# A change to a kernel

A Trainium2 kernel in raw Bass. Each change is traced through the code before it is run; then its result is given, and at the end why.

## The inputs

The reference program's inputs, by name, type and shape:

~~~text
L0_attn_x: float32 [4, 512, 128]
L0_attn_W: float32 [32, 128]
L0_attn_b: float32 [32]
L0_ffn_U1: float32 [128, 32]
L0_ffn_V1: float32 [32, 512]
L0_ffn_b1: float32 [512]
L0_ffn_U2: float32 [512, 32]
L0_ffn_V2: float32 [32, 128]
L0_ffn_b2: float32 [128]
L0_c: float32 [4, 128]
L0_wmod: float32 [128, 768]
L1_attn_Wa: float32 [128, 128]
L1_attn_ba: float32 [128]
L1_attn_Wb: float32 [128, 128]
L1_attn_bb: float32 [128]
L1_attn_Wc: float32 [128, 128]
L1_attn_bc: float32 [128]
L1_ffn_r1_w: float32 [64, 134]
L1_ffn_r1_b: float32 [64]
L1_ffn_r2_w: float32 [32, 64]
L1_ffn_w_up: float32 [32, 512, 128]
L1_ffn_w_down: float32 [32, 128, 256]
L1_ffn_a_up: float32 [16, 256, 128]
L1_ffn_a_down: float32 [16, 128, 128]
L1_c: float32 [4, 128]
L1_wmod: float32 [128, 768]
L2_attn_Wq: float32 [128, 1024]
L2_attn_Wk: float32 [128, 1024]
L2_attn_Wv: float32 [128, 1024]
L2_attn_Wo: float32 [1024, 128]
L2_attn_bo: float32 [128]
L2_ffn_W_r: float32 [128, 128]
L2_ffn_W_k: float32 [128, 128]
L2_ffn_W_v: float32 [128, 128]
L2_ffn_mu_r: float32 [128]
L2_ffn_mu_k: float32 [128]
L2_c: float32 [4, 128]
L2_wmod: float32 [128, 768]
L3_attn_wq: float32 [1024, 128]
L3_attn_wk: float32 [256, 128]
L3_attn_wv: float32 [256, 128]
L3_attn_wo: float32 [128, 1024]
L3_attn_q_norm_w: float32 [64]
L3_attn_k_norm_w: float32 [64]
L3_ffn_wqkv: float32 [2, 128, 1536]
L3_ffn_q_scale: float32 [2, 64]
L3_ffn_k_scale: float32 [2, 64]
L3_ffn_wo: float32 [2, 512, 128]
L3_ffn_ln_g: float32 [2, 128]
L3_ffn_ln_b: float32 [2, 128]
L3_ffn_w1: float32 [2, 128, 682]
L3_ffn_b1: float32 [2, 682]
L3_ffn_w2: float32 [2, 341, 128]
L3_ffn_b2: float32 [2, 128]
L3_c: float32 [4, 128]
L3_wmod: float32 [128, 768]
~~~

## The kernel

This version passes the check below. Parts that the changes do not touch are left out, as marked.

~~~python
from contextlib import ExitStack
import numpy as np
import concourse.bass as bass
from concourse import mybir
F32 = mybir.dt.float32
U32 = mybir.dt.uint32
ALU = mybir.AluOpType
ACT = mybir.ActivationFunctionType
AX_X = mybir.AxisListType.X
C = 128
B = 4
T = 512
# ... lines 13 to 22 left out
E = 32
CAP = int(1.25 * N / E)
# ... lines 25 to 32 left out
HID = int(C * 4 * 2 / 3)
VEC = {}
for _name, _n in (("ffn0_b1", 4), ("ffn0_b2", 1), ("scan_ba", 1), ("scan_bb", 1), ("scan_bc", 1),
# ... lines 36 to 39 left out
    VEC[_name] = (sum(n for _, n in VEC.values()), _n)
NVEC = sum(n for _, n in VEC.values())
def adaln_blocks(nc, d, out):
    ctx = ExitStack()
    with ctx:
# ... lines 45 to 54 left out
        def sem(name):
            if name not in sems:
                sems[name] = ctx.enter_context(nc.semaphore(name))
            return sems[name]
        pair = ctx.enter_context(nc.psum_tensor("pair", [128, 2, 512], F32))
        bank = [pair[:, i, :] for i in range(2)]
# ... lines 61 to 90 left out
        att_mask = sb("att_mask", [128, T])
# ... lines 92 to 116 left out
        def hh(b, lo, n):
            return h[:, b, PAD + lo:PAD + lo + n]
# ... lines 119 to 139 left out
        def ln_centred(pe, k, b):
# ... lines 141 to 147 left out
            if n >= 3:
                pe.wait_ge(sem("ln_normed"), n if 24 <= n < 28 else n - 1 if n >= 30 else n - 2)
# ... lines 150 to 157 left out
        def ln_pe(pe, k, before=None, behind_two=None, behind=None):
            def centred(b):
                if before:
                    before(b)
# ... lines 162 to 177 left out
        def ln_root(act, k, b):
# ... lines 179 to 182 left out
            nc.scalar.activation(ln_log[:, n % 2, :], bank[1 if n >= 28 else 3][:, :], ACT.Ln,
                                 bias=eps_col[:, 0:1]).then_inc(sem("ln_log"), 1)
            act.wait_ge(sem("ln_log"), n + 1)
            if n >= 2:
                act.wait_ge(sem("ln_normed"), n - 1)
            nc.scalar.activation(ln_rstd[:, n % 2, :], ln_log[:, n % 2, :], ACT.Exp, scale=-0.5) \
# ... lines 189 to 198 left out
        def ln_normed(dve, k, b):
# ... lines 200 to 203 left out
            nc.vector.tensor_tensor(ln_norm[:, n % 2, :], ln_bank(n), ln_rstd[:, n % 2, :],
                                    ALU.mult).then_inc(sem("ln_normed"), 1)
        def ln_dve(dve, k, ahead=None):
            for b in range(B):
                if ahead:
                    ahead(b)
                ln_normed(dve, k, b)
        def ln_scaled(pool, k, b):
# ... lines 212 to 214 left out
            pool.wait_ge(sem("ln_normed"), n + 1)
            dst = conv_h[:, T * b:T * b + T] if k == 0 else mlp_in[b] if k >= 8 else hb(b)
            scale, bias = (scale1(k, b), shift(k, b)) if k < 8 else (v("ln_g", k - 8), v("ln_b", k - 8))
            nc.gpsimd.tensor_scalar(dst, ln_norm[:, n % 2, :], scale, bias, ALU.mult, ALU.add) \
# ... lines 219 to 232 left out
        def mod_dve(dve, bank_at, lo, hi):
            raw = bank_at[:, 24 * lo:24 * hi].rearrange("p (l i j b) -> p l i j b", i=2, j=3, b=B)
            into = mod[:, lo:hi, :, :].rearrange("p l (i j) b -> p l i j b", j=3)
            above, below = gate_above[:, lo:hi, :, :], gate_below[:, lo:hi, :, :]
            for l in range(hi - lo):
# ... lines 238 to 240 left out
            for l in range(hi - lo):
# ... lines 242 to 245 left out
            for l in range(hi - lo):
# ... lines 247 to 250 left out
            for l in range(hi - lo):
# ... lines 252 to 269 left out
        def conv_pe(pe):
# ... lines 271 to 277 left out
            pe.wait_ge(sem("ln_normed"), 4)
# ... lines 279 to 295 left out
        def htok_act(act, b, base, source):
            act.wait_ge(sem("htok_raw"), base + b + 1)
            nc.scalar.activation(htok[:, TB * b:TB * b + TB, :],
                                 source[:, :].rearrange("p (i c) -> p i c", i=TB), ACT.Copy) \
              .then_inc(sem("htok_ready"), 1)
        def conv_act(act):
            act.wait_ge(sem("conv_shifted"), 1)
            nc.scalar.activation(logit[:, :, :], logit[:, :, :], ACT.Exp).then_inc(sem("conv_exp"), 1)
# ... lines 304 to 306 left out
            for b in range(B):
                act.wait_ge(sem("conv_band"), 2 * b + 2)
                nc.scalar.activation(bank[4 + b][:, :], zeros[:, :], ACT.Copy).then_inc(sem("pv_zeroed"), 1)
# ... lines 310 to 347 left out
        def lr_pe(pe):
# ... lines 349 to 352 left out
            def up(b):
# ... lines 354 to 356 left out
                for f in range(FB):
                    lo = 32 * f
                    pe.matmul(bank[4 + f][:, :], lr_v1[lo:lo + 32, :], lr_p[lo:lo + 32, b, :],
# ... lines 360 to 379 left out
            pe.wait_ge(sem("ln_normed"), 8)
# ... lines 381 to 387 left out
        def lr_act(act):
            for b in range(B):
                if b >= 2:
                    act.wait_ge(sem("lr_q_raw"), b - 1)
                for f in range(FB):
                    act.wait_ge(sem("up_raw"), FB * b + f + 1)
                    nc.scalar.activation(lr_h[:, b % 2, f, :], bank[4 + f][:, :], ACT.Gelu_apprx_tanh,
                                         bias=v("ffn0_b1", f)).then_inc(sem("up_acted"), 1)
# ... lines 396 to 429 left out
        def scan_pe(pe):
            pe.wait_ge(sem("ln_normed"), 12)
# ... lines 432 to 438 left out
        def scan_act(act):
            for b in range(B):
                if b >= 2:
                    act.wait_ge(sem("x_ready"), 8 + b - 1)
                for i, (dst, f, bias) in enumerate(((scan_a, ACT.Sigmoid, "scan_ba"), (scan_b, ACT.Tanh, "scan_bb"),
                                                    (scan_c, ACT.Sigmoid, "scan_bc"))):
                    act.wait_ge(sem("scan_raw"), 3 * b + i + 1)
                    nc.scalar.activation(dst[:, b % 2, :], scan_banks(b)[i][:, :], f, bias=v(bias)) \
# ... lines 447 to 483 left out
        score = tmp_sb("score", [128, 4, B, E])
# ... lines 485 to 507 left out
        row = tmp_sb("row", [CAP, E])
# ... lines 509 to 534 left out
        def moe_pe(pe):
            pe.wait_ge(sem("moe_loaded"), 112)
            pe.wait_ge(sem("ln_normed"), 16)
# ... lines 538 to 564 left out
            for g in range(4):
                last = pe.transpose(bank[5][:, 128 * g:128 * g + 128],
                                    score[:, g, :, :].rearrange("p j e -> p (j e)"), ident[:, :])
# ... lines 568 to 637 left out
        def moe_act_engine(act):
# ... lines 639 to 644 left out
            for b in range(B):
                act.wait_ge(sem("moe_hid_raw"), b + 1)
                nc.scalar.activation(r_hid[:, b, :], bank[b][0:64, :], ACT.Gelu, bias=v("r1_b")[0:64, :]) \
                  .then_inc(sem("moe_hid_ready"), 1)
            act.wait_ge(sem("moe_shifted"), 1)
            nc.scalar.activation(prob[:, :, :], prob[:, :, :], ACT.Exp).then_inc(sem("moe_acted_on"), 1)
            nc.scalar.preload_act_table(ACT.Silu)
            def turned(g):
                act.wait_ge(sem("xgT_raw"), g + 1)
                nc.scalar.activation(xgT[:, g % 4, :], bank[6 + g % 2][:, 256:256 + 2 * CAP], ACT.Copy) \
# ... lines 655 to 678 left out
        def moe_dve(dve):
# ... lines 680 to 716 left out
            nc.vector.tensor_tensor(score[:, :, :, :].rearrange("p g j e -> p j g e"),
# ... lines 718 to 785 left out
            L(nc.vector.tensor_copy(row[:, :], bank[0][0:CAP, 0:E]))
            L(nc.vector.tensor_tensor(row[:, :], row[:, :], bank[0][0:CAP, E:2 * E], ALU.add))
            nc.vector.tensor_copy(row_from[:, :], row[:, :]).then_inc(sem("moe_rows"), 1)
            L(nc.vector.tensor_scalar(row_none[:, :], row[:, :], 0.0, 4.0 * N, ALU.is_equal, ALU.mult))
            L(nc.vector.tensor_tensor(row[:, :], row[:, :], row_none[:, :], ALU.add))
            nc.vector.tensor_copy(row_to[:, :], row[:, :]).then_inc(sem("moe_rows"), 1)
# ... lines 792 to 838 left out
            sp.wait_ge(sem("htok_ready"), 2 * B)
            for k in range(2):
                sp.dma_start(rows_of(htok_dram, k, 0, TILES), htok[:, :, :]).then_inc(sem("moe_zeroed"), 16)
            sp.wait_ge(sem("moe_best"), 1)
            for j in range(B):
                sp.dma_start(cand[:, j, 0:CAP], best[E * j:E * j + E, :]).then_inc(sem("moe_spread"), 16)
            for u in range(2, 4):
                sp.dma_start(moe_w[u][:, :], d["moe_w"][u, :, :]).then_inc(sem(f"moe_w_loaded{u}"), 16)
            for g in range(4, G):
                sp.wait_ge(sem("moe_y"), g - 3)
                sp.dma_start(moe_w[g % 4][:, :], d["moe_w"][g, :, :]).then_inc(sem(f"moe_w_loaded{g % 4}"), 16)
            for i in range(4):
                sp.wait_ge(sem(f"moe_stored{i}"), 32 * (G // 4))
            for b in range(B):
                for k in range(2):
                    sp.dma_start(y_tok[:, k, TB * b:TB * b + TB, :], rows_of(y_dram, k, TB * b, TB)) \
                      .then_inc(sem(f"rows_loaded{b}"), 16)
        def moe_near_pool(pool):
            pool.wait_ge(sem("moe_loaded"), 112)
            nc.gpsimd.tensor_scalar(r1_z[:, :], r1_z[:, :], 1.0 / C, None, ALU.mult).then_inc(sem("moe_near"), 1)
            for b in range(B):
                pool.wait_ge(sem("moe_magnitude"), b + 1)
                nc.gpsimd.tensor_scalar(near_zero[:, b, :], near_zero[:, b, :], 1e-6, None, ALU.is_lt) \
                  .then_inc(sem("moe_near"), 1)
        def moe_pool(pool):
            def fetch(g):
                for q in range(2):
                    nc.gpsimd.indirect_dma_start(
                        xg[:, g % 8, q, :], None, htok_dram,
                        bass.IndirectOffsetOnAxis(row_from[:, 2 * g + q:2 * g + q + 1], 0)) \
                      .then_inc(sem(f"rows_fetched{g % 4}"), 16)
            pool.wait_ge(sem("moe_zeroed"), 16 * (2 * B + 3))
            pool.wait_ge(sem("moe_rows"), 1)
            for g in range(AHEAD):
                if g >= 4:
                    pool.wait_ge(sem(f"rows_fetched{g % 4}"), 32)
                fetch(g)
            pool.wait_ge(sem("moe_rows"), 2)
            for g in range(G):
                pool.wait_ge(sem("moe_y_read"), g + 1)
                for q in range(2):
                    nc.gpsimd.indirect_dma_start(
                        y_dram, bass.IndirectOffsetOnAxis(row_to[:, 2 * g + q:2 * g + q + 1], 0), y_slot[g % 4][:, q, :],
                        None, bounds_check=2 * N, oob_is_err=False).then_inc(sem(f"moe_stored{g % 4}"), 16)
                if g + AHEAD < G:
                    fetch(g + AHEAD)
# ... lines 885 to 893 stand in the diff
        CHUNK_AT = {c: 128 * (4 * f + i) for f, fill in enumerate(FILLS) for i, c in enumerate(fill)}
        q_rope = [tmp_sb(f"q_rope{i}", [128, T]) for i in range(2)]
        k_rope = [tmp_sb(f"k_rope{i}", [128, T]) for i in range(2)]
        rope_part = [tmp_sb(f"rope_part{i}", [128, T]) for i in range(4)]
        v_tok = [tmp_sb(f"v_tok{i}", [128, TB, 128]) for i in range(3)]
        soft = [tmp_sb(f"soft{i}", [128, 2, 1280]) for i in range(2)]
        softT = tmp_sb("softT", [128, len(FILLS) * 512])
        neg_max = tmp_sb("neg_max", [128, 2, 8])
        exp_sum = tmp_sb("exp_sum", [128, 2, 8])
        exp_inv = tmp_sb("exp_inv", [128, 2, 8])
        head_out = [tmp_sb(f"head_out{i}", [128, T]) for i in range(2)]
# ... lines 905 to 914 stand in the diff
            b, p = divmod(u, PAIRS)
            if piece == 0 and p == 0:
                pe.wait_ge(sem("h_ready"), 16 + b + 1)
            if u or piece:
                pe.wait_ge(sem("proj_read"), 3 * u + piece)
            if piece < 2:
                last = pe.matmul(bank[0][:, :], att_w[:, p, piece, :], hb(b), start=True, stop=True)
            else:
                for t in range(TB):
# ... lines 924 to 953 stand in the diff
            if chunks[0] == 0:
                if u:
                    pe.wait_ge(sem("pair_added"), added(u - 1))
                pe.wait_ge(sem("proj_read"), 3 * u + 3)
            for jc in chunks:
                pe.wait_ge(sem("pt_ready"), 5 * u + (2, 4, 5, 4)[jc])
                for hd in range(2):
                    lo, at = 64 * hd, CHUNK_AT[hd, jc, jc]
                    last = pe.matmul(bank[7][lo:lo + 64, 128 * jc:T], v_tok[u % 3][:, jc, lo:lo + 64],
                                     softT[:, at:at + T - 128 * jc], start=(jc == 0), stop=(jc == 2))
            if jc == 2:
                last.then_inc(sem("pv_raw"), 1)
        def att_output(pe, u):
            pe.wait_ge(sem("pv_read"), u + 1)
            pe.matmul(bank[7][:, :], att_wo[:, u % PAIRS, :], head_out[u % 2][:, :], start=True, stop=True) \
              .then_inc(sem("att_out"), 1)
        def norm4_pe(pe):
            moe_out_pe(pe, 0)
            moe_out_pe(pe, 1)
            ln_centred(pe, 4, 0)
            ln_variance(pe, 4, 0)
            moe_out_pe(pe, 2)
            ln_centred(pe, 4, 1)
            ln_variance(pe, 4, 1)
            moe_out_pe(pe, 3)
            pe.wait_ge(sem("att_w_loaded"), 32)
            att_project(pe, 0, 0)
            ln_centred(pe, 4, 2)
            ln_variance(pe, 4, 2)
            ln_centred(pe, 4, 3)
            att_project(pe, 0, 1)
# ... lines 985 to 1038 stand in the diff
                ln_squared(act, 4, b)
                ln_root(act, 4, b)
        def att_act(act):
            def transposed(u, f):
# ... lines 1043 to 1049 stand in the diff
                if u >= 3:
                    act.wait_ge(sem("pv_raw"), B + u - 2)
# ... lines 1052 to 1088 stand in the diff
            for b in range(3):
                ln_root(act, 5, b)
                if b < 2:
                    ln_squared(act, 5, b + 1)
        def att_rope(dve, u, piece):
            dve.wait_ge(sem("proj_raw"), 3 * u + piece + 1)
            if u:
                dve.wait_ge(sem("roped"), 4 * u - 2 + 2 * piece)
# ... lines 1097 to 1109 stand in the diff
                moe_sums_dve(dve, b)
                moe_add_dve(dve, b - 1)
            ln_normed(dve, 4, 0)
            moe_add_dve(dve, B - 1)
            ln_normed(dve, 4, 1)
            dve.wait_ge(sem("att_tables"), 32)
            att_rope(dve, 0, 0)
            ln_normed(dve, 4, 2)
            att_rope(dve, 0, 1)
            ln_normed(dve, 4, 3)
        def att_dve(dve):
            def inverse(u, half):
# ... lines 1122 to 1132 stand in the diff
            def heads(u):
                dve.wait_ge(sem("pv_raw"), B + u + 1)
                if u >= 2:
                    dve.wait_ge(sem("att_out"), u - 1)
                nc.vector.tensor_copy(head_out[u % 2][:, :], bank[7][:, :]).then_inc(sem("pv_read"), 1)
            def add(u):
                b = u // PAIRS
                if u % PAIRS == 0:
                    dve.wait_ge(sem("h_ready"), 16 + b + 1)
                    nc.vector.tensor_scalar(x[:, b, :], x[:, b, :], gate_bo[:, b:b + 1], None, ALU.add) \
                      .then_inc(sem("pair_added"), 1)
                dve.wait_ge(sem("att_out"), u + 1)
                dve.wait_ge(sem("pair_added"), added(u) - 1)
                nc.vector.scalar_tensor_tensor(x[:, b, :], bank[7][:, :], gate(4, b), x[:, b, :], ALU.mult, ALU.add) \
# ... lines 1147 to 1179 stand in the diff
        def att_pool(pool):
            def rope(u, piece):
                into = (q_rope, k_rope)[piece][u % 2]
                pool.wait_ge(sem("proj_read"), 3 * u + piece + 1)
                nc.gpsimd.tensor_tensor(rope_part[2 * piece + 1][:, :], rope_part[2 * piece + 1][:, :],
                                        rope_tab[:, 2 * piece + 1, :], ALU.mult).then_inc(sem("roped"), 1)
                if u >= 2:
                    pool.wait_ge(sem("s_raw"), 3 * u - 3)
                pool.wait_ge(sem("roped"), 4 * u + 2 * piece + 1)
                nc.gpsimd.tensor_tensor(into[:, :], rope_part[2 * piece][:, :], rope_part[2 * piece + 1][:, :],
                                        ALU.add).then_inc(sem("roped"), 1)
            ln_scaled(pool, 4, 0)
            ln_scaled(pool, 4, 1)
            pool.wait_ge(sem("att_tables"), 32)
            for u in range(UNITS):
                rope(u, 0)
                rope(u, 1)
                if u == 0:
                    ln_scaled(pool, 4, 2)
                    ln_scaled(pool, 4, 3)
        next_block()
        shifted = tmp_sb("shifted", [C, B, TP])
        scaled_tab = tmp_sb("scaled_tab", [128, 4, T])
        mask_bf = tmp_sb("mask_bf", [128, NBLK * 128], mybir.dt.bfloat16)
        ident_bf = tmp_sb("ident_bf", [128, 128], mybir.dt.bfloat16)
        under.append(scope[0])
        scope[0] = ExitStack()
        mix_move, mix_r = scaled_tab[:, 0:2, :], scaled_tab[:, 2:4, :]
        mix_k, mix_gate = shifted[:, 0:2, PAD:TP], shifted[:, 2:4, PAD:TP]
        mix_below = [zeros[:, :], att_mask[:, :]]
        mix_square = htok[:, 8:16, :].rearrange("p (i t) c -> p i (t c)", i=2)
        def mix_products(pe, b):
            pe.wait_ge(sem("mix_in"), 2 * b + 2)
            if b:
                pe.wait_ge(sem("x_ready"), 16 + b)
            pe.matmul(bank[5][:, :], mix_w[:, 0, :], mix_r[:, b % 2, :], start=True, stop=True) \
              .then_inc(sem("mix_kr"), 1)
            pe.matmul(bank[4][:, :], mix_w[:, 1, :], mix_k[:, b % 2, :], start=True, stop=True) \
              .then_inc(sem("mix_kr"), 1)
        def mix_values(pe, b):
            pe.wait_ge(sem("mix_squared"), b + 1)
            pe.matmul(bank[4][:, :], mix_w[:, 2, :], mix_square[:, b % 2, :], start=True, stop=True) \
              .then_inc(sem("mix_v"), 1)
        def mix_gates(act, b):
            e, below = mix_gate[:, b % 2, :], mix_below[b % 2]
            act.wait_ge(sem("mix_kr"), 2 * b + 1)
            if b >= 2:
                act.wait_ge(sem("x_ready"), 16 + b - 1)
            nc.scalar.activation(e, bank[5][:, :], ACT.Abs).then_inc(sem("mix_gated"), 1)
            act.wait_ge(sem("mix_kr"), 2 * b + 2)
            nc.scalar.activation(mix_square[:, b % 2, :], bank[4][:, :], ACT.Relu).then_inc(sem("mix_relued"), 1)
            act.wait_ge(sem("mix_gated"), 4 * b + 1)
            nc.scalar.activation(e, e, ACT.Exp, scale=-1.0).then_inc(sem("mix_gated"), 1)
            act.wait_ge(sem("mix_gated"), 4 * b + 2)
            nc.scalar.activation(below, e, ACT.Ln, bias=one_col[:, 0:1]).then_inc(sem("mix_gated"), 1)
            act.wait_ge(sem("mix_gated"), 4 * b + 3)
            nc.scalar.activation(below, below, ACT.Exp, scale=-1.0).then_inc(sem("mix_gated"), 1)
# ... lines 1237 to 1276 left out
        def win_alloc(tag, keys):
            return {"keys": keys,
                    "q": [tmp_sb(f"win_q{i}_{tag}", [128, T]) for i in range(2)],
                    "soft": [tmp_sb(f"win_soft{i}_{tag}", [128, NBLK, keys]) for i in range(2)],
                    "softT": tmp_sb(f"win_softT_{tag}", [128, NBLK * 128]),
                    "neg_max": tmp_sb(f"win_neg_max_{tag}", [128, 2, NBLK]),
                    "sum": tmp_sb(f"win_sum_{tag}", [128, 2, NBLK]),
                    "inv": tmp_sb(f"win_inv_{tag}", [128, 2, NBLK]),
                    "out": [tmp_sb(f"win_out{i}_{tag}", [128, T]) for i in range(2)],
# ... lines 1286 to 1290 left out
        def on(W, step, u, *rest):
            if 0 <= u < W.units:
                step(u, *rest)
        def side(hd, half):
            return hd ^ half
        def win_scores(pe, W, a, u, key_parts, mask=None):
            if u:
                pe.wait_ge(sem("win_exp"), W.at("win_exp", u))
            if mask is not None:
                for half in range(2):
                    for hd in range(2):
                        lo, to = 64 * hd, 64 * side(hd, half)
                        pe.matmul(bank[2 + half][to:to + 64, :], ident_bf[lo:lo + 64, lo:lo + 64],
                                  mask[lo:lo + 64, 512 * half:512 * half + 512], start=True, stop=True)
            for k in range(4):
                for n in range(len(key_parts(k))):
                    for half in range(2):
                        j = 4 * half + k
                        at, keys = key_parts(j)[n]
                        for hd in range(2):
                            lo, to = 64 * hd, 64 * side(hd, half)
                            src = keys(lo)
                            last = pe.matmul(bank[2 + half][to:to + 64, 128 * k + at:128 * k + at + src.shape[-1]],
                                             a["q"][u % 2][lo:lo + 64, 64 * j:64 * j + 64], src,
                                             start=mask is None, stop=True, skip_group_check=mask is not None)
            last.then_inc(sem("win_s"), 1)
        def win_transpose(pe, W, a, u, half):
# ... lines 1318 to 1320 left out
            for k in range(4):
                last = pe.transpose(bank[4 + 3 * half][0:a["keys"], 128 * k:128 * k + 128],
                                    a["soft"][u % 2][:, 4 * half + k, :], ident[:, :])
            last.then_inc(sem("win_pt"), 1)
        def win_values(pe, W, a, u, values_of):
            if u:
                pe.wait_ge(sem("pair_added"), W.at("pair_added", u))
            for half in range(2):
                pe.wait_ge(sem("win_pt_read"), W.at("win_pt_read", u, half + 1))
                for j in range(4 * half, 4 * half + 4):
                    for hd in range(2):
                        lo, at = 64 * hd, 128 * j + 64 * side(hd, half)
                        last = pe.matmul(bank[6][lo:lo + 64, 64 * j:64 * j + 64], values_of(u, j)[:, lo:lo + 64],
                                         a["softT"][0:a["keys"], at:at + 64], start=True, stop=True)
# ... lines 1335 to 1338 left out
        def win_exps(act, W, a, u, half, rq=None):
            act.wait_ge(sem("win_max"), W.at("win_max", u, half + 1))
            for k in range(4):
                j = 4 * half + k
                nc.scalar.activation(a["soft"][u % 2][:, j, :], bank[2 + half][:, 128 * k:128 * k + a["keys"]], ACT.Exp,
                                     bias=a["neg_max"][:, u % 2, j:j + 1],
                                     scale=1.0 if rq is None else rq[:, u % 2, j:j + 1]).then_inc(sem("win_exp"), 1)
        def win_transposed(act, W, a, u, half):
# ... lines 1347 to 1349 left out
            nc.scalar.activation(a["softT"][0:a["keys"], 512 * half:512 * half + 512], bank[4 + 3 * half][0:a["keys"], :],
                                 ACT.Copy).then_inc(sem("win_pt_read"), 1)
        def win_tiles(a, half):
            return bank[2 + half][:, :].rearrange("p (j k) -> p j k", j=4)[:, :, 0:a["keys"]]
        def win_sums(dve, W, a, u, half):
            js = slice(4 * half, 4 * half + 4)
            dve.wait_ge(sem("win_exp"), W.at("win_exp", u, 4 * half + 4))
            nc.vector.tensor_reduce(a["sum"][:, u % 2, js], a["soft"][u % 2][:, js, :], AX_X, ALU.add) \
# ... lines 1358 to 1371 left out
        def win_divide(pool, W, a, u, half):
            js = slice(4 * half, 4 * half + 4)
            pool.wait_ge(sem("win_inv"), W.at("win_inv", u, half + 1))
            nc.gpsimd.tensor_tensor(a["soft"][u % 2][:, js, :], a["soft"][u % 2][:, js, :],
                                    a["inv"][:, u % 2, js].unsqueeze(2).to_broadcast([128, 4, a["keys"]]), ALU.mult) \
# ... lines 1377 to 1419 left out
        def kv_root(act, j):
            act.wait_ge(sem("kv_ssq"), j + 1)
            nc.scalar.activation(kv_log[:, j % 2, :], bank[3][:, :], ACT.Ln, bias=rms_eps[:, 0:1],
                                 scale=1.0 / 64).then_inc(sem("kv_logged"), 1)
# ... lines 1424 to 1426 left out
            nc.scalar.activation(kv_rs[:, j % 2, :], kv_log[:, j % 2, :], ACT.Exp, scale=-0.5) \
              .then_inc(sem("kv_rs_ready"), 1)
        def kv_take(act, f):
            act.wait_ge(sem("kv_v_raw"), f + 1)
            nc.scalar.activation(kv_v[f // 4][0:SHORT, 2 * (f % 4):2 * (f % 4) + 2, :],
                                 bank[(7, 1)[f % 2]][0:SHORT, :].rearrange("p (i c) -> p i c", i=2), ACT.Copy) \
# ... lines 1433 to 1437 left out
        def mid_pe(pe):
            pe.wait_ge(sem("early_loaded"), 96)
            pe.wait_ge(sem("pt_ready"), 5 * UNITS)
            for s in range(B + 2):
                mix, norm, j, f = s < B, 1 <= s <= B, 2 * (s - 2), 4 * (s - 2)
# ... lines 1443 to 1446 left out
                if norm:
# ... lines 1448 to 1461 left out
                if norm:
# ... lines 1463 to 1469 left out
        def mid_act(act):
            for s in range(B + 2):
                mix, norm, j, f = s < B, 1 <= s <= B, 2 * (s - 2), 4 * (s - 2)
# ... lines 1473 to 1477 left out
                if norm:
# ... lines 1479 to 1485 left out
                if norm:
# ... lines 1487 to 1491 left out
        def mid_dve(dve):
# ... lines 1493 to 1495 left out
            for s in range(B + 2):
# ... lines 1497 to 1500 left out
                if s == 0:
                    ln_normed(dve, 5, 3)
                if s >= 2:
                    kv_scale(dve, 2 * (s - 2))
                if 1 <= s <= B:
                    ln_normed(dve, 6, s - 1)
# ... lines 1507 to 1522 left out
        def alibi_pe(pe):
            pe.wait_ge(sem("ln_normed"), 28)
            pe.wait_ge(sem("x_ready"), 20)
            W, a = W6, A6
            def key_parts(u):
                b, p = divmod(u, PAIRS)
                return lambda j: [(0, lambda lo: kv_k[p % 2][lo:lo + 64, b, 64 * j + 128 - SHORT:64 * j + 128])]
            def project(u):
# ... lines 1531 to 1547 left out
            def transpose(u, half):
                win_transpose(pe, W, a, u, half)
            def values(u):
                win_values(pe, W, a, u, lambda u, j: kv_v[u // PAIRS][0:SHORT, j, 128 * (u % 2):128 * (u % 2) + 128])
            def output(u):
                win_output(pe, W, a, u, alibi_wo[:, u % PAIRS, :])
            for s in slots(W):
# ... lines 1555 to 1567 left out
                on(W, project, s + 3)
                on(W, values, s)
# ... lines 1570 to 1578 left out
        def alibi_act(act):
# ... lines 1580 to 1586 left out
            def log(u):
                act.wait_ge(sem("win_ssq"), W.at("win_ssq", u, 1))
                nc.scalar.activation(a["log"][:, 0, :], bank[1][:, :], ACT.Ln, bias=rms_eps[:, 0:1],
                                     scale=1.0 / 64).then_inc(sem("win_log"), 1)
            def root(u):
# ... lines 1592 to 1594 left out
                nc.scalar.activation(a["rs"][:, 0, :], a["log"][:, 0, :], ACT.Exp, scale=-0.5) \
# ... lines 1596 to 1620 left out
        def alibi_dve(dve):
# ... lines 1622 to 1625 left out
            def bias(u, half):
# ... lines 1627 to 1630 left out
            def maxes(u, half):
                dve.wait_ge(sem("win_biased"), W.at("win_biased", u, half + 1))
                nc.vector.tensor_reduce(a["neg_max"][:, u % 2, 4 * half:4 * half + 4], win_tiles(a, half), AX_X, ALU.max,
# ... lines 1634 to 1647 left out
            def inverse(u, half):
                win_inverse(dve, W, a, u, half)
            for s in slots(W):
                left = W.units - s
                on(W, heads, s - 1)
                if left < 2:
                    ln_normed(dve, 7, 1 - left)
                on(W, bias, s + 1, 0)
                on(W, maxes, s + 1, 0)
                on(W, bias, s + 1, 1)
# ... lines 1658 to 1661 left out
                on(W, inverse, s + 1, 0)
                on(W, sums, s + 1, 1)
                on(W, inverse, s + 1, 1)
            for b in range(B):
                if b >= 2:
                    ln_normed(dve, 7, b)
# ... lines 1668 to 1708 left out
        def local_pe(pe, l):
            W, a = layers[l], A7
            def tokens(b, lo, n):
                return shifted[:, b, PAD + lo:PAD + lo + n]
            def key_parts(u):
                k = win_k[u % 2]
                def parts(j):
                    if j % 2:
                        return [(0, lambda lo: k[lo:lo + 64, 64 * j:64 * j + 128])]
                    return [(0, lambda lo: k[lo:lo + 64, PAD + 64 * j:PAD + 64 * j + 64]),
                            (64, lambda lo: k[lo:lo + 64, 64 * j:64 * j + 64])]
                return parts
            def project(u, piece):
                b, p = divmod(u, LP)
# ... lines 1723 to 1729 left out
                elif piece == 0:
                    pe.wait_ge(sem("ln_normed"), 31)
                if piece == 1 and u:
                    pe.wait_ge(sem("win_v_read"), W.at("win_v_read", u))
                elif piece == 1:
                    pe.wait_ge(sem("ln_normed"), 32 + 4 * l)
# ... lines 1736 to 1744 left out
            def query_sums(u):
# ... lines 1746 to 1749 left out
                for k in range(4):
                    for half in range(2):
                        for hd in range(2):
                            lo, to, j = 64 * hd, 64 * side(hd, half), 4 * half + k
                            last = pe.matmul(bank[half][to:to + 64, k:k + 1], a["sq"][lo:lo + 64, 0, 64 * j:64 * j + 64],
                                             head_sum[lo:lo + 64, lo:lo + 1], start=True, stop=True)
# ... lines 1756 to 1770 left out
            def transpose(u, half):
                win_transpose(pe, W, a, u, half)
            def values(u):
                if l and u == 0:
                    pe.wait_ge(sem("mlp_added"), B)
                win_values(pe, W, a, u, values_of)
# ... lines 1777 to 1779 left out
            for s in slots(W):
# ... lines 1781 to 1783 left out
                on(W, project, s + 2, 1)
# ... lines 1785 to 1796 left out
                on(W, project, s + 2, 2)
                on(W, project, s + 3, 0)
                on(W, values, s)
# ... lines 1800 to 1804 left out
        def local_act(act, l):
# ... lines 1806 to 1813 left out
            def query_log(u):
# ... lines 1815 to 1817 left out
                nc.scalar.activation(log_q[:, :, :], pair[:, :, 0:NBLK // 2], ACT.Ln, bias=tiny[:, 0:1],
                                     scale=2.0 ** 30).then_inc(sem("win_log"), 1)
            def query_root(u):
# ... lines 1821 to 1823 left out
                nc.scalar.activation(rs_q[:, :], log_q[:, :, :].rearrange("p h k -> p (h k)"), ACT.Exp, scale=-0.5,
                                     bias=ln_clip[:, 0:1]).then_inc(sem("win_rs"), 1)
            def key_log(u):
                act.wait_ge(sem("win_ssq"), W.at("win_ssq", u, 2))
                nc.scalar.activation(a["log"][:, 1, :], bank[1][:, :], ACT.Ln, bias=tiny[:, 0:1], scale=2.0 ** 30) \
                  .then_inc(sem("win_log"), 1)
            def key_root(u):
# ... lines 1831 to 1833 left out
                nc.scalar.activation(a["rs"][:, 1, :], a["log"][:, 1, :], ACT.Exp, scale=-0.5, bias=ln_clip[:, 0:1]) \
                  .then_inc(sem("win_rs"), 1)
            def take_values(u):
# ... lines 1837 to 1840 left out
                nc.scalar.activation(v_odd[u % 3][:, :, :], tiles, ACT.Copy)
                nc.scalar.activation(v_even[u % 3][0:64, :, :], tiles[0:64, :, :], ACT.Copy)
                nc.scalar.activation(v_even[u % 3][64:128, 1:, :], tiles[64:128, 0:TB - 1, :], ACT.Copy) \
# ... lines 1844 to 1872 left out
        def local_dve(dve, l):
# ... lines 1874 to 1884 left out
            def scaled_maxes(u, half):
# ... lines 1886 to 1888 left out
                nc.vector.tensor_tensor(a["neg_max"][:, u % 2, js], raw_max[:, u % 2, js], rq[:, u % 2, js], ALU.mult) \
# ... lines 1890 to 1903 left out
            def inverse(u, half):
                win_inverse(dve, W, a, u, half)
            for s in slots(W):
# ... lines 1907 to 1910 left out
                if left < 2:
                    ln_normed(dve, k, 1 - left)
# ... lines 1913 to 1920 left out
                on(W, inverse, s + 1, 0)
                on(W, sums, s + 1, 1)
                on(W, inverse, s + 1, 1)
# ... lines 1924 to 1926 left out
            ln_normed(dve, k, 2)
            ln_normed(dve, k, 3)
        def local_pool(pool, l):
# ... lines 1930 to 1940 left out
            def scale(u):
# ... lines 1942 to 1947 left out
            for s in slots(W):
# ... lines 1949 to 1952 left out
                on(W, scale, s + 2)
# ... lines 1954 to 1961 left out
        def prefetch_sp(sp):
            sp.wait_ge(sem("att_out"), UNITS)
# ... lines 1964 to 1975 left out
        def mlp_pe(pe, l):
            def up(f):
                b, c = divmod(f, 3)
# ... lines 1979 to 1983 left out
                for half in range(2):
                    lo = HID * half + 128 * c
                    last = pe.matmul(up_bank(f, half)[0:n, :], w1[:, l, lo:lo + n], mlp_in[b], start=True, stop=True)
                last.then_inc(sem("up_raw"), 1)
            def down(f):
                b, c = divmod(f, 3)
                n = min(128, HID - 128 * c)
                pe.wait_ge(sem("mlp_hidden"), 12 * l + f + 1)
                if c == 0 and b == 0:
                    pe.wait_ge(sem("ln_normed"), 4 * (8 + l) + 3)
# ... lines 1994 to 2007 left out
        def mlp_act(act, l):
            for f in range(12 * l, 12 * l + 12):
# ... lines 2010 to 2014 left out
                nc.scalar.activation(mlp_gelu[f % 2][0:n, :], up_bank(f, 1)[0:n, :], ACT.Gelu,
                                     bias=v("b1g", 3 * l + c)[0:n, :]).then_inc(sem("up_acted"), 1)
# ... lines 2017 to 2040 left out
        def _(sp):
# ... lines 2042 to 2068 left out
            sp.dma_start(att_mask[:, :], d["att_mask"]).then_inc(sem("att_tables"), 16)
# ... lines 2070 to 2078 left out
        def _(pool):
# ... lines 2080 to 2103 left out
        def _(act):
# ... lines 2105 to 2122 left out
        def _(dve):
# ... lines 2124 to 2155 left out
        def _(pe):
# ... lines 2157 to 2180 left out
def _layouts(a):
# ... lines 2182 to 2189 left out
    def put(name, *cols):
        for i, col in enumerate(cols):
            vec[:len(col), VEC[name][0] + i] = col
# ... lines 2193 to 2252 left out
    d["att_mask"] = np.where(np.arange(T)[None, :] - 384 <= np.arange(128)[:, None], 0.0, -1e30).astype(f)
# ... lines 2254 to 2279 left out
    sc = base[:, None] ** ((t[None, :].astype(np.float64) - T // 2) / 32.0)
    cos, sin, sc = (np.tile(np.repeat(t, 2, 0), (2, 1)) for t in (np.cos(ang), np.sin(ang), sc))
    sin = sin * np.where(p % 2 == 0, -1.0, 1.0)[:, None]
    d["qk_tab"] = np.stack([8 * cos * sc, 8 * sin * sc, cos / sc, sin / sc], 1).astype(f)
# ... lines 2284 to 2297 left out
~~~

## The check

Each version is built for the chip and then run in the instruction-level simulator with its race detector on. The run must end, and the outputs must be finite and agree with the reference within bounds. A version can fail by a data race, a semaphore race, a deadlock, NaN or inf, wrong values, a read of memory that it has not written, or a refusal by the build. The simulator fills memory that was never written with NaN and refuses most reads of bytes that still belong to an earlier tile.

## Change 1, to the kernel above

~~~diff
--- before.py
+++ after.py
@@ -885,9 +885,9 @@
         next_block()
         UNITS = B * PAIRS
         TILE_AT = [64 * t * (t + 1) for t in range(TB)]
-        STEPS = [[(3, 0)], [(2, 0), (0, 384)], [(1, 0)]]
-        STEP_END = [2, 6, 8]
-        TILE_ORDER = [t for step in STEPS for t, _ in step]
+        SCORE_ORDER = [(3, 0), (3, 1), (1, 0), (1, 1), (2, 0), (0, 0), (2, 1), (0, 1)]
+        BANK_MAXED = {(3, 0): 1, (3, 1): 2, (1, 0): 4, (1, 1): 4, (2, 0): 6, (0, 0): 6, (2, 1): 8, (0, 1): 8}
+        TILES_RAW = {3: 1, 1: 2, 2: 3, 0: 3}
         FILLS = [[(0, 0, t) for t in range(4)], [(1, 0, t) for t in range(4)],
                  [(0, 1, 1), (0, 1, 2), (0, 1, 3), (0, 3, 3)], [(1, 1, 1), (1, 1, 2), (1, 1, 3), (1, 3, 3)],
                  [(0, 2, 2), (0, 2, 3), (1, 2, 2), (1, 2, 3)]]
@@ -905,10 +905,11 @@
         gate_bo = tmp_sb("gate_bo", [128, B])
         def keys(t):
             return 128 * (t + 1)
-        def score_bank(u, s, hd):
-            return bank[1 + 2 * ((3 * u + s) % 2) + hd]
+        def score_at(t, hd):
+            at, col = {3: (1 + hd, 0), 1: (5, 256 * hd), 2: (3 + hd, 0), 0: (3 + hd, 384)}[t]
+            return bank[at][:, col:col + keys(t)]
         def stat_at(t, hd):
-            return 2 * TILE_ORDER.index(t) + hd
+            return SCORE_ORDER.index((t, hd))
         def added(u):
             return u + 1 + u // PAIRS + 1
         def att_project(pe, u, piece):
@@ -924,30 +925,37 @@
                     last = pe.matmul(bank[0][:, 128 * t:128 * t + 128], hh(b, 128 * t, 128), att_w[:, p, 2, :],
                                      start=True, stop=True)
             last.then_inc(sem("proj_raw"), 1)
-        def att_scores(pe, u, s):
-            if s == 0:
-                pe.wait_ge(sem("roped"), 4 * u + 4)
-                if u == 0:
-                    pe.wait_ge(sem("ln_normed"), 20)
-            if 3 * u + s >= 2:
-                before, step = divmod(3 * u + s - 2, 3)
-                pe.wait_ge(sem("s_exp"), 8 * before + STEP_END[step])
-            for t, at in STEPS[s]:
-                for hd in range(2):
-                    lo = 64 * hd
-                    last = pe.matmul(score_bank(u, s, hd)[:, at:at + keys(t)],
-                                     q_rope[u % 2][lo:lo + 64, 128 * t:128 * t + 128],
-                                     k_rope[u % 2][lo:lo + 64, 0:keys(t)], start=True, stop=True)
-            last.then_inc(sem("s_raw"), 1)
+        def att_scores(pe, u):
+            def product(hd, t, lo=0, hi=None):
+                hi, row = hi or keys(t), 64 * hd
+                return pe.matmul(score_at(t, hd)[:, lo:hi], q_rope[u % 2][row:row + 64, 128 * t:128 * t + 128],
+                                 k_rope[u % 2][row:row + 64, lo:hi], start=True, stop=True)
+            pe.wait_ge(sem("roped"), 4 * u + 4)
+            if u == 0:
+                pe.wait_ge(sem("ln_normed"), 20)
+            else:
+                pe.wait_ge(sem("s_exp"), 8 * u - 6)
+            product(0, 3)
+            product(1, 3).then_inc(sem("s_raw"), 1)
+            if u:
+                pe.wait_ge(sem("s_exp"), 8 * u)
+            product(0, 2, 0, 256)
+            product(1, 1)
+            product(0, 1)
+            product(1, 2, 0, 256).then_inc(sem("s_raw"), 1)
+            product(0, 2, 256, 384)
+            product(1, 2, 256, 384)
+            product(0, 0)
+            product(1, 0).then_inc(sem("s_raw"), 1)
         def att_transpose(pe, u, f):
             if f < 2:
                 pe.wait_ge(sem("p_normed"), u + 1)
                 pe.wait_ge(sem("p_normed_act"), 2 * u + f + 1)
-            if 5 * u + f >= 2:
-                pe.wait_ge(sem("pt_ready"), 5 * u + f - 1)
+            if 5 * u + f >= 1:
+                pe.wait_ge(sem("pt_ready"), 5 * u + f)
             for i, (hd, jc, t) in enumerate(FILLS[f]):
                 at = TILE_AT[t] + 128 * jc
-                last = pe.transpose(bank[5 + (5 * u + f) % 2][:, 128 * i:128 * i + 128],
+                last = pe.transpose(bank[6][:, 128 * i:128 * i + 128],
                                     soft[u % 2][:, hd, at:at + 128], ident[:, :])
             last.then_inc(sem("pt_raw"), 1)
         def att_values(pe, u, chunks):
@@ -985,54 +993,47 @@
             ln_variance(pe, 4, 3)
         def att_pe(pe):
             for u in range(-2, UNITS + 1):
-                score, project, work, out = 0 <= u + 1 < UNITS, u + 2 < UNITS, 0 <= u < UNITS, u >= 1
+                score, project, work, out = 0 <= u + 1 < UNITS, u + 3 < UNITS, 0 <= u < UNITS, u >= 1
                 if score:
-                    att_scores(pe, u + 1, 0)
-                if project and u > -2:
-                    att_project(pe, u + 2, 0)
-                if score:
-                    att_scores(pe, u + 1, 1)
+                    att_scores(pe, u + 1)
                 if work:
                     att_transpose(pe, u, 0)
-                    att_transpose(pe, u, 1)
+                if u + 2 < UNITS:
+                    att_project(pe, u + 2, 2)
                 if u == UNITS - 1:
                     pe.wait_ge(sem("s_exp"), 8 * UNITS)
                     ln_variance(pe, 5, 0)
                 if u == UNITS:
                     ln_centred(pe, 5, 2)
+                if work:
+                    att_transpose(pe, u, 1)
+                if project:
+                    att_project(pe, u + 3, 0)
+                if work:
+                    att_transpose(pe, u, 2)
                 if out:
                     att_output(pe, u - 1)
                 if u == UNITS - 1:
                     ln_centred(pe, 5, 1)
                 if work:
-                    att_transpose(pe, u, 2)
-                if project and u > -2:
-                    att_project(pe, u + 2, 1)
-                if score:
-                    att_scores(pe, u + 1, 2)
+                    att_transpose(pe, u, 3)
+                if project:
+                    att_project(pe, u + 3, 1)
                 if work:
-                    att_transpose(pe, u, 3)
                     att_transpose(pe, u, 4)
-                    att_values(pe, u, (0,))
-                if project:
-                    att_project(pe, u + 2, 2)
-                if work:
-                    att_values(pe, u, (1, 3, 2))
+                    att_values(pe, u, (0, 1, 3, 2))
                 if u == UNITS - 2:
                     pe.wait_ge(sem("proj_read"), 3 * UNITS)
                     ln_centred(pe, 5, 0)
                 if u == UNITS - 1:
                     ln_variance(pe, 5, 1)
             ln_variance(pe, 5, 2)
-        def att_exps(act, u, s, hd):
-            par = u % 2
-            act.wait_ge(sem("s_max"), 8 * u + STEP_END[s] - (0 if hd else len(STEPS[s])))
-            for t, at in STEPS[s]:
-                n = stat_at(t, hd)
-                nc.scalar.activation(soft[par][:, hd, TILE_AT[t]:TILE_AT[t] + keys(t)],
-                                     score_bank(u, s, hd)[:, at:at + keys(t)], ACT.Exp, scale=-1.0,
-                                     bias=neg_max[:, par, n:n + 1], accum_out=exp_sum[:, par, n:n + 1]) \
-                  .then_inc(sem("s_exp"), 1)
+        def att_exp(act, u, t, hd):
+            par, n = u % 2, stat_at(t, hd)
+            act.wait_ge(sem("s_max"), 8 * u + BANK_MAXED[t, hd])
+            nc.scalar.activation(soft[par][:, hd, TILE_AT[t]:TILE_AT[t] + keys(t)], score_at(t, hd), ACT.Exp, scale=-1.0,
+                                 bias=neg_max[:, par, n:n + 1], accum_out=exp_sum[:, par, n:n + 1]) \
+              .then_inc(sem("s_exp"), 1)
         def norm4_act(act):
             nc.scalar.preload_act_table_set("natural_log_exp_and_others")
             for b in range(B):
@@ -1043,7 +1044,7 @@
                 if f == 0 and u:
                     act.wait_ge(sem("pv_raw"), B + u)
                 act.wait_ge(sem("pt_raw"), 5 * u + f + 1)
-                nc.scalar.activation(softT[:, 512 * f:512 * f + 512], bank[5 + (5 * u + f) % 2][:, :], ACT.Copy) \
+                nc.scalar.activation(softT[:, 512 * f:512 * f + 512], bank[6][:, :], ACT.Copy) \
                   .then_inc(sem("pt_ready"), 1)
             def values(u):
                 act.wait_ge(sem("proj_raw"), 3 * u + 3)
@@ -1052,37 +1053,40 @@
                 nc.scalar.activation(v_tok[u % 3][:, :, :], bank[0][:, :].rearrange("p (i c) -> p i c", i=TB),
                                      ACT.Copy).then_inc(sem("proj_read"), 1)
             def norm(u, hd, t):
-                act.wait_ge(sem("s_inv"), 2 * u + 1)
+                act.wait_ge(sem("s_inv"), 2 * u + (1 if t == 3 else 2))
                 n = stat_at(t, hd)
                 p = soft[u % 2][:, hd, TILE_AT[t]:TILE_AT[t] + keys(t)]
                 return nc.scalar.activation(p, p, ACT.Copy, scale=exp_inv[:, u % 2, n:n + 1])
             for u in range(-2, UNITS + 1):
-                score, project, work = 0 <= u + 1 < UNITS, u + 2 < UNITS, 0 <= u < UNITS
+                score, work = 0 <= u + 1 < UNITS, 0 <= u < UNITS
                 if score:
-                    att_exps(act, u + 1, 0, 0)
-                    att_exps(act, u + 1, 0, 1)
+                    att_exp(act, u + 1, 3, 0)
+                    att_exp(act, u + 1, 3, 1)
                 if work:
                     transposed(u, 0)
+                if u + 2 < UNITS:
+                    values(u + 2)
+                if score:
+                    att_exp(act, u + 1, 1, 0)
+                if work:
                     transposed(u, 1)
                 if score:
-                    att_exps(act, u + 1, 1, 0)
+                    att_exp(act, u + 1, 1, 1)
                 if work:
                     transposed(u, 2)
                 if score:
-                    att_exps(act, u + 1, 1, 1)
+                    att_exp(act, u + 1, 2, 0)
+                    att_exp(act, u + 1, 0, 0)
                 if work:
                     transposed(u, 3)
                 if score:
-                    att_exps(act, u + 1, 2, 0)
-                    att_exps(act, u + 1, 2, 1)
+                    att_exp(act, u + 1, 2, 1)
+                    att_exp(act, u + 1, 0, 1)
                 if work:
                     transposed(u, 4)
                 if score:
+                    norm(u + 1, 1, 3)
                     norm(u + 1, 0, 2).then_inc(sem("p_normed_act"), 1)
-                if project:
-                    values(u + 2)
-                if score:
-                    norm(u + 1, 1, 3)
                     norm(u + 1, 1, 2).then_inc(sem("p_normed_act"), 1)
                 if u == UNITS - 2:
                     ln_squared(act, 5, 0)
@@ -1097,13 +1101,11 @@
             nc.vector.tensor_tensor(rope_part[2 * piece][:, :], bank[0][:, :], rope_tab[:, 2 * piece, :], ALU.mult)
             nc.vector.stream_shuffle(rope_part[2 * piece + 1][:, :], bank[0][:, :], SWAP) \
               .then_inc(sem("proj_read"), 1)
-        def att_maxes(dve, u, s, hd):
-            dve.wait_ge(sem("s_raw"), 3 * u + s + 1)
-            for t, at in STEPS[s]:
-                n = stat_at(t, hd)
-                sc = score_bank(u, s, hd)[:, at:at + keys(t)]
-                nc.vector.tensor_tensor_reduce(sc, sc, att_mask[:, T - keys(t):T], -1.0, 3e38, ALU.add, ALU.min,
-                                               neg_max[:, u % 2, n:n + 1]).then_inc(sem("s_max"), 1)
+        def att_max(dve, u, t, hd):
+            n, sc = stat_at(t, hd), score_at(t, hd)
+            dve.wait_ge(sem("s_raw"), 3 * u + TILES_RAW[t])
+            nc.vector.tensor_tensor_reduce(sc, sc, att_mask[:, T - keys(t):T], -1.0, 3e38, ALU.add, ALU.min,
+                                           neg_max[:, u % 2, n:n + 1]).then_inc(sem("s_max"), 1)
         def norm4_dve(dve):
             moe_sums_dve(dve, 0)
             for b in range(1, B):
@@ -1122,11 +1124,11 @@
                 par = u % 2
                 if u >= 2 and half == 0:
                     dve.wait_ge(sem("p_normed_act"), 2 * u - 2)
-                dve.wait_ge(sem("s_exp"), 8 * u + STEP_END[1 + half])
+                dve.wait_ge(sem("s_exp"), 8 * u + 4 * half + 4)
                 nc.vector.reciprocal(exp_inv[:, par, 4 * half:4 * half + 4], exp_sum[:, par, 4 * half:4 * half + 4]) \
                   .then_inc(sem("s_inv"), 1)
             def norm(u, hd, t):
-                dve.wait_ge(sem("s_inv"), 2 * u + (1 if t >= 2 else 2))
+                dve.wait_ge(sem("s_inv"), 2 * u + (1 if t in (1, 3) else 2))
                 n = stat_at(t, hd)
                 p = soft[u % 2][:, hd, TILE_AT[t]:TILE_AT[t] + keys(t)]
                 return nc.vector.tensor_scalar(p, p, exp_inv[:, u % 2, n:n + 1], None, ALU.mult)
@@ -1147,33 +1149,30 @@
                   .then_inc(sem("pair_added"), 1)
             link(dve, "dve", nc.vector.tensor_scalar(gate_bo[:, :], mod[:, 2, 2, :], v("attn2_bo"), None, ALU.mult))
             for u in range(-2, UNITS + 1):
-                score, project, out = 0 <= u + 1 < UNITS, u + 2 < UNITS, u >= 1
+                score, project, out = 0 <= u + 1 < UNITS, u + 3 < UNITS, u >= 1
                 if out:
                     heads(u - 1)
                 if u == UNITS:
                     ln_normed(dve, 5, 0)
                 if score:
-                    att_maxes(dve, u + 1, 0, 0)
-                    att_maxes(dve, u + 1, 0, 1)
-                if project and u > -2:
-                    att_rope(dve, u + 2, 0)
+                    for t, hd in SCORE_ORDER:
+                        att_max(dve, u + 1, t, hd)
+                if project:
+                    att_rope(dve, u + 3, 0)
                 if score:
-                    att_maxes(dve, u + 1, 1, 0)
-                    att_maxes(dve, u + 1, 1, 1)
+                    inverse(u + 1, 0)
                 if out:
                     add(u - 1)
-                if project and u > -2:
-                    att_rope(dve, u + 2, 1)
                 if score:
-                    inverse(u + 1, 0)
-                    att_maxes(dve, u + 1, 2, 0)
-                    att_maxes(dve, u + 1, 2, 1)
                     norm(u + 1, 0, 3)
+                    norm(u + 1, 1, 1)
+                    norm(u + 1, 0, 1)
+                if project:
+                    att_rope(dve, u + 3, 1)
+                if score:
                     inverse(u + 1, 1)
                     norm(u + 1, 0, 0)
-                    norm(u + 1, 1, 1)
-                    norm(u + 1, 1, 0)
-                    norm(u + 1, 0, 1).then_inc(sem("p_normed"), 1)
+                    norm(u + 1, 1, 0).then_inc(sem("p_normed"), 1)
             ln_normed(dve, 5, 1)
             mix_inputs(dve, 0)
             ln_normed(dve, 5, 2)
~~~

### Trace

1. The diff, in its order.
 - Tables: `SCORE_ORDER`, `BANK_MAXED`, `TILES_RAW` replace `STEPS`.
 - `score_at`: t=3 in bank 1+hd; t=1 in bank 5 at column 256*hd; t=2 in bank 3+hd at 0; t=0 in bank 3+hd at 384. `stat_at` is re-indexed.
 - `att_scores`: ten matmuls per unit, three `s_raw`, waits on `s_exp`.
 - `att_transpose` and `transposed`: bank 6 only.
 - `att_pe`, `att_act`, `att_dve`: new orders, and projections one unit further ahead.
 - `att_exp`, `att_max`, `inverse`, `norm`: new thresholds.

2. Shapes. t=3 fills 512 columns of bank 1 or 2. t=1 takes 0:256 and 256:512 of bank 5. t=2 takes 0:384 and t=0 takes 384:512 of bank 3 or 4. The split products `0:256` and `256:384` together give 384. Every write fits one 2 KiB bank. All use `start=True, stop=True` and none accumulates, so a bank-wide clear of written-bits loses nothing.

3. Statistics. `stat_at` gives 0 to 3 for (3,0), (3,1), (1,0), (1,1), and 4 to 7 for the others. ACT runs its exps in that order, so `inverse` half 0 waiting `8 * u + 4` covers its sums, and half 1 waits `8u+8`. DVE norms on t=3 or 1 wait `2u+1`, and t=0 waits `2u+2`. ACT norms (1,3) at `2u+1` and both t=2 at `2u+2`. All eight tiles are normalised once.

4. Does DVE rewrite a bank while ACT reads it? The maxes follow `SCORE_ORDER`. For unit 0 the exps wait 1, 2, 4, 4, 6, 6, 8, 8. Bank 5 has both maxes by 4, bank 3 both by 6, bank 4 both by 8. The in-place mask write and the exp read of one bank are therefore ordered.

5. Does PE overwrite live scores? Unit 1 waits `s_exp >= 2` for banks 1 and 2, then 8 before banks 3, 4, 5. Unit 7 waits 50 and 56. These are exactly the previous unit's readers. DVE starts t=3 at `3u+1`, t=1 at `3u+2`, t=2 and t=0 at `3u+3`. PE's last writes after the second increment go to banks 3 and 4, which no reader has yet been allowed to open.

6. Transposes. `5u+f = 1` waits `pt_ready >= 1`; unit 1, f=0 waits 5. Each fill waits for the preceding copy, so one bank is enough. f=0 needs `p_normed_act` `2u+1`, behind (1,3) and (0,2) on ACT's FIFO; f=1 needs `2u+2`. `p_normed` follows the last DVE norm.

7. Projection order. `norm4_pe` supplies (0,0) and (0,1). At u=-2 PE issues (0,2), (1,0), (1,1); at u=-1 it issues (1,2), (2,0), (2,1). Projection (1,0) waits `proj_read` 3, supplied by ACT's `values(0)` at u=-2; (1,1) waits 4, supplied by DVE's rope (1,0). At the end u+3=`UNITS`-1 occurs at u=`UNITS`-4, and its piece 2 at u=`UNITS`-3, before the wait `3 * UNITS`.

8. Could the extra lead deadlock? Rope (3,0) at DVE u=0 waits `roped >= 10`, meaning Pool's rope (2,0). Pool there waits `s_raw >= 3`, which is unit 0's scores, issued at u=-1. `att_values(0)` waits `pair_added` only for u>0; at u=1 it waits for `add(0)`, behind `inverse(2,0)`, which needs exp (1,1) of unit 2, behind `transposed(1,1)`. PE issues that transpose before `att_values(1)`. No cycle appears. `v_tok` reuse by `values(3)` waits `pv_raw` for unit 0. `q_rope` reuse waits for unit u-2's last score.

9. Tail. ACT emits unit `UNITS`-1's last exp in iteration `UNITS`-2, so PE's `s_exp` wait at `UNITS`-1 resolves. `ln_variance(pe, 5, 0)` comes after it. The bank choices inside `ln_centred` are in omitted lines. The first use of banks 1 to 5 keeps `ln_normed >= 20`.

10. Can PE's own writes meet in a bank? Each product reads `q_rope[...][row:row + 64]` with `row = 64 * hd`, so hd 0 occupies array rows 0–63 and hd 1 rows 64–127. The output covers all 128 partitions, hence all four quadrants. Before the change, `1 + 2*(...) + hd` gave the two heads separate banks in every step. Now the run is:
 - `product(0, 2, 0, 256)`: rows 0–63, bank 3
 - `product(1, 1)`: rows 64–127, bank 5, columns 256:512
 - `product(0, 1)`: rows 0–63, bank 5, columns 0:256
 - `product(1, 2, 0, 256)`: rows 64–127, bank 4.

11. Does anything order the second and third? No semaphore stands between them. The Trainium skill's PSUM page says different row tiles may not access the same bank at the same time, that software must synchronise them, and that disjoint columns still collide in one bank and quadrant. Queue order does not suffice: the skill's TensorE page has matmuls of different row tiles overlapping, with starts about 4 ns apart. Both first products stream 256 columns. `product(0, 1)` can enter rows 0–63 when `product(0, 2, 0, 256)` leaves them, while `product(1, 1)`, started a few nanoseconds later, is still draining into bank 5. The interleaving avoids a full 256-column overlap but leaves the edge open.

12. Does other code relax this? `win_scores` sends the row halves to different partition halves of a bank through `side(hd, half)`, and `lr_pe` gives each 32-row tile its own bank. Neither puts two row tiles in one bank and quadrant. Banks 1 to 4 of the new layout also keep one head each; only bank 5 mixes them, once in every unit.

13. Weighing: counts, in-place reuse and ordering across engines close. The remaining fault is the pair of unordered row-tile writes into bank 5, met at unit 0. It should be reported as a PSUM bank conflict if the detector follows row-tile concurrency; values would otherwise be right. The forecast is a data race on bank 5.

Verdict before the run: it fails with a data race (chance of passing: 36 in 100).

### Result

The version failed with a data race.

~~~text
PsumBankConflict: PSUM bank conflict (core 0): PE WRITE(bank5) and the earlier PE WRITE(bank5) both use PSUM bank 5, partitions 0-31, and nothing orders them: the earlier instruction is PE instruction #615 and engine PE is only synchronized with PE instructions through #610. PSUM collision: two Tensor Engine matmuls from different row tiles (stationary operands at SBUF partitions 64 and 0, tiling mode 64x128) write the same PSUM bank quadrant (partitions 0-127 and 0-127) without ordering. The PE array runs different row tiles of one tiling mode concurrently; on trn2 this is NRT error 1004 (PSUM_COLLISION) at 4 or more fp32 columns per matmul and silently wrong sums at 1-2 columns.
Prior Instruction I-10477 :  PE Matmult out=[dt.float32@bank5_set+256:[[512, 128], [1, 256]]] in=[dt.float32@k_rope0_set+32768:[[512, 64], [1, 256]], dt.float32@q_rope0_set+32896:[[512, 64], [1, 128]]] start_tensor_calc=True stop_tensor_calc=True tile_size=(64, 128) tile_position=(64, 0) 
Current Instruction I-10478 :  PE Matmult out=[dt.float32@bank5_set:[[512, 128], [1, 256]]] in=[dt.float32@k_rope0_set:[[512, 64], [1, 256]], dt.float32@q_rope0_set+128:[[512, 64], [1, 128]]] start_tensor_calc=True stop_tensor_calc=True tile_size=(64, 128) tile_position=(0, 0) 
~~~

## Trying a fix

Steps 10 and 11 found this fault: instruction #615, `product(1, 1)` at `tile_position=(64, 0)`, and the following `product(0, 1)` at `(0, 0)` both write bank 5 unordered. PE must wait for the first's completion; a dedicated semaphore leaves every `s_raw` count intact.

~~~diff
--- before.py
+++ after.py
@@ -941,5 +941,6 @@
                 pe.wait_ge(sem("s_exp"), 8 * u)
             product(0, 2, 0, 256)
-            product(1, 1)
+            product(1, 1).then_inc(sem("s_row_tile"), 1)
+            pe.wait_ge(sem("s_row_tile"), u + 1)
             product(0, 1)
             product(1, 2, 0, 256).then_inc(sem("s_raw"), 1)
~~~

The increment rides on the first matmul and fires at its completion, once per unit, so `u + 1` holds PE until bank 5 is free of rows 64 to 127. Nothing else is waited for, hence no deadlock is added. Banks 1 to 4 keep one head each. The risks are one more hardware semaphore, whose total rests on omitted lines, and a later fault in the new orders or the layernorm tail that this stop hid. A pass is likely. Chance of passing: 83 in 100.

The patched version passed the check.

The run confirms that the pair in bank 5 was the fault and that no fault hidden by it stops the check; the patched version was not run on a chip. The patch cures it: the increment is on the matmul and fires at its completion. It adds one semaphore and, once per unit, holds PE's later instructions until `product(1, 1)` has completed. No other bank of `score_at` mixes the heads, so no second place needs mending.

## Why change 1 failed

The deciding rule is in the Trainium skill's PSUM page and in the message: different row tiles of one tiling mode may not write one bank × quadrant together, and software must order them. Before the change, `score_bank` gave each head its own bank, which protected these lines. With 256 columns each, a chip is exposed to error 1004; not run there.

The trace in hindsight. The verdict before the run was right. Steps 10 and 11 decided it: they set out the issue run, the two row tiles and the missing wait. Recounted: ten products and three `s_raw` per unit, `s_exp` 2 and 8 for unit 1, 50 and 56 for unit 7, `roped` 10 for rope (3, 0). Step 11's point, that `product(0, 2, 0, 256)` ahead of the pair leaves the edge open, is settled for the checker, which asks for ordering and not for timing. Step 13's "values would otherwise be right" was not run on the failing version; the patched version, with the same products, agreed with the reference within bounds. Step 9 rested in part on the omitted lines of `ln_centred`. Step 1's "projections one unit further ahead" is true of pieces 0 and 1 only: `att_pe` still issues piece 2 for unit `u + 2`, as step 7 has it.

To carry over. When a new PSUM layout puts matmuls of one tiling mode whose operands start at different row-tile partitions into one bank and the same quadrants, check for a completion wait or an explicit drain between them, since disjoint columns and PE queue order do not separate them.
